# A change to a kernel

A Trainium2 kernel in Tile for eight cores. Each change is traced through the code before it is run; then its result is given, and at the end why.

## The inputs

From the reference program:

~~~python
kernel_name = 'mk_hybrid_d1_jaxref_r8_3efc69'
~~~

The reference program's inputs, by name, type and shape, before any split over the cores:

~~~text
L0_attn_a_x: bfloat16 [16, 256, 128]
L0_attn_a_Wq: bfloat16 [128, 128]
L0_attn_a_bq: bfloat16 [128]
L0_attn_a_Wk: bfloat16 [128, 128]
L0_attn_a_bk: bfloat16 [128]
L0_attn_a_Wv: bfloat16 [128, 128]
L0_attn_a_bv: bfloat16 [128]
L0_attn_a_Wo: bfloat16 [128, 128]
L0_attn_a_bo: bfloat16 [128]
L0_attn_a_nrope_freq: bfloat16 [1]
L0_attn_b_attn_w: bfloat16 [384, 128]
L0_attn_b_attn_b: bfloat16 [384]
L0_attn_b_out_w: bfloat16 [128, 128]
L0_attn_b_out_b: bfloat16 [128]
L0_ffn_w1_w: bfloat16 [512, 128]
L0_ffn_w1_s: bfloat16 [512]
L0_ffn_w2_w: bfloat16 [512, 128]
L0_ffn_w2_s: bfloat16 [512]
L0_ffn_h1_w: bfloat16 [512, 512]
L0_ffn_h1_s: bfloat16 [512]
L0_ffn_h2_w: bfloat16 [512, 512]
L0_ffn_h2_s: bfloat16 [512]
L0_ffn_w3_w: bfloat16 [128, 512]
L0_ffn_w3_s: bfloat16 [128]
~~~

## The kernel

This version passes the check below.

~~~python
import contextlib
import math
import numpy as np
import concourse.bass as bass
import concourse.tile as tile
from concourse import mybir
from concourse.libnrt import PhysicalAddress, get_dma_mask_from_physical, logical_to_physical_core_id
F32 = mybir.dt.float32
BF = mybir.dt.bfloat16
ACTF = mybir.ActivationFunctionType
ALU = mybir.AluOpType
PI = math.pi
EPS = 1e-5
BASE_FREQ = 10000.0
MIN_L = 1.0 - 17 / 100.0
SDT_L = (BASE_FREQ - MIN_L * BASE_FREQ) * 2.0
ROPE_SCALE = 2.0 * PI / 255.0
SET_EXP = "natural_log_exp_and_others"
SET_EXP_TANH = "exp_and_others"
SET_SILU = "silu_and_others"
SET_GELU = "gelu_and_others"
def input_shard_spec():
    c = ("core_a", "core_b", "hbm")
    spec = {"L0_attn_a_x": (c, None, None), "L0_attn_b_attn_w": (c, None), "L0_attn_b_out_w": (c, None)}
    c4 = ("core_a", "core_b")
    spec |= {"L0_ffn_h1_w": (c4, "hbm"), "L0_ffn_h2_w": (c4, "hbm"), "L0_ffn_w3_w": (None, c4)}
    spec |= {"L0_ffn_w1_w": (c4, None), "L0_ffn_w2_w": (c4, None)}
    for n in ("w1", "w2", "h1", "h2"):
        spec[f"L0_ffn_{n}_s"] = (c4,)
    return spec
def _consts():
    p = np.arange(128)
    d = p % 64
    spatial = d >= 32
    j = (d - 32) % 16
    c = np.zeros((128, 10), np.float32)
    c[:, 0] = np.where(spatial, -j / 16.0, 0.0)
    c[:, 1] = np.where(spatial, ROPE_SCALE, 0.0)
    for i in range(4):
        c[:, 2 + i] = p % 32 // 8 == i
        c[:, 6 + i] = p // 32 == i
    return c
def kernel(tc: tile.TileContext, ins: dict, outs: list) -> None:
    nc = tc.nc
    out = outs[0][:, :, :]
    PE, ACT, DVE, POOL = nc.tensor, nc.scalar, nc.vector, nc.gpsimd
    g = lambda n: ins["L0_" + n][tuple(slice(None) for _ in ins["L0_" + n].shape)]
    with contextlib.ExitStack() as es:
        cp = es.enter_context(tc.sbuf_pool(name="cp", bufs=1))
        wk = es.enter_context(tc.sbuf_pool(name="wk", bufs=2))
        pS = es.enter_context(tc.psum_pool(name="pS", bufs=4))
        pF = es.enter_context(tc.psum_pool(name="pF", bufs=3))
        pM = es.enter_context(tc.psum_pool(name="pM", bufs=1))
        def S_t(shape, dt=F32):
            return pS.tile(shape, dt, tag="S", name="psS")
        def F_t(shape, dt=F32):
            return pF.tile(shape, dt, tag="F", name="psF")
        Mb = pM.tile([128, 2, 256], F32, tag="M", name="psM")
        mc = [0]
        def M_t(shape, dt=F32):
            mc[0] += 1
            t = Mb[:, mc[0] % 2]
            if dt != F32:
                t = t.bitcast(dt)
            n = math.prod(shape[1:])
            t = t[0 : shape[0], 0:n]
            return t if len(shape) == 2 else t.rearrange("p (a b) -> p a b", b=shape[-1])
        def fill(ps, n):
            for _ in range(n):
                PE.matmul(ps, ones[:, 0:128], ones[:, 0:256], start=True, stop=True)
        last_act = [None]
        def chain(bi):
            if last_act[0] is not None:
                tc.add_manual_dep(
                    bi.ins, last_act[0],
                    mybir.DependencyInfo(mybir.DependencyClass.NoSync, mybir.DependencyReason.DATA),
                    reason="activation table order",
                )
            last_act[0] = bi.ins.name
            return bi
        act = lambda *a, **k: chain(ACT.activation(*a, **k))
        table = lambda n: chain(ACT.preload_act_table_set(n))
        table(SET_SILU)
        ident = cp.tile([128, 128], BF, name="ident")
        m01 = cp.tile([128, 128], BF, name="m01")
        ninf = cp.tile([128, 4, 128], BF, name="ninf")
        ones = cp.tile([128, 512], BF, name="ones")
        bpi = cp.tile([128, 2], F32, name="bpi")
        eps = cp.tile([128, 1], F32, name="eps")
        nhalf = cp.tile([128, 2], F32, name="nhalf")
        wrot = cp.tile([128, 2, 128], BF, name="wrot")
        zb = cp.tile([128, 4, 128], BF, name="zb")
        zo = cp.tile([128, 2, 128], BF, name="zo")
        tio = cp.tile([128, 2, 128], F32, name="tio")
        DVE.memset(ones[:, 0:128], 1.0)
        DVE.memset(ones[:, 128:512], 1.0)
        DVE.memset(zb[:], 0.0)
        POOL.affine_select(ident[:], ones[:, 0:128], pattern=[[1, 128]], compare_op=ALU.is_equal, fill=0.0, base=0, channel_multiplier=-1)
        DVE.memset(bpi[:, 0:1], -PI / 2)
        DVE.memset(bpi[:, 1:2], -PI / 4)
        DVE.memset(eps[:], EPS)
        DVE.memset(nhalf[:], -0.5)
        DVE.memset(wrot[:], 0.0)
        DVE.memset(zo[:], 0.0)
        POOL.iota(tio[:], pattern=[[1, 2], [2, 128]], base=0, channel_multiplier=0, allow_small_or_imprecise_dtypes=True)
        warm = F_t([128, 512])
        for _ in range(8):
            PE.matmul(warm[:], ones[:, 0:128], ones[:], start=True, stop=True)
        frq = cp.tile([128, 1], BF, name="frq")
        cst = cp.tile([128, 10], F32, name="cst")
        ctab = nc.inline_tensor(_consts(), name="ctab")
        xin = cp.tile([128, 2, 2, 128], BF, name="xin")
        wa = cp.tile([128, 4, 128], BF, name="wa")
        rows = cp.tile([1, 8, 128], BF, name="rows")
        rw = cp.tile([128, 7, 128], BF, name="rw")
        rb = cp.tile([64, 128], BF, name="rb")
        sc16 = cp.tile([128, 5], BF, name="sc16")
        wdma = lambda i, n: nc.sync.dma_start(out=wa[:, i], in_=g("attn_a_" + n)[:, :])
        rdma = lambda dst, n, eng=POOL: eng.dma_start(out=dst, in_=g(n)[:].unsqueeze(0))
        sdma = lambda c, n, eng: eng.dma_start(out=sc16[:, c : c + 1], in_=g(f"ffn_{n}_s")[:].unsqueeze(1))
        xv = g("attn_a_x").rearrange("b (p j) e -> b p j e", j=2)
        nc.sync.dma_start(out=frq[:], in_=g("attn_a_nrope_freq")[:].partition_broadcast(128))
        nc.sync.dma_start(out=xin[:, 0], in_=xv[0])
        nc.sync.dma_start(out=cst[:], in_=ctab[:, :])
        nc.sync.dma_start(out=xin[:, 1], in_=xv[1])
        rdma(zb[0:1, 0], "attn_a_bq")
        rdma(zb[0:1, 1], "attn_a_bk")
        nc.sync.dma_start(out=rw[:, 0], in_=g("ffn_w1_w")[:, :])
        sdma(0, "w1", nc.sync)
        wdma(0, "Wq")
        wdma(1, "Wk")
        rdma(rows[0:1, 2], "attn_a_bv", nc.sync)
        rdma(rows[0:1, 3], "attn_a_bo", nc.sync)
        nc.sync.dma_start(out=rw[:, 1], in_=g("ffn_w2_w")[:, :])
        sdma(1, "w2", nc.sync)
        nc.sync.dma_start(out=rw[:, 2:4], in_=g("ffn_h1_w").rearrange("p (k i) -> p k i", k=2))
        sdma(2, "h1", nc.sync)
        wdma(2, "Wv")
        wdma(3, "Wo")
        nc.sync.dma_start(out=rw[:, 4:6], in_=g("ffn_h2_w").rearrange("p (k i) -> p k i", k=2))
        sdma(3, "h2", nc.sync)
        nc.sync.dma_start(out=rw[:, 6], in_=g("ffn_w3_w")[:, :])
        sdma(4, "w3", nc.sync)
        nc.sync.dma_start(out=rb[0:48], in_=g("attn_b_attn_w")[:, :])
        nc.sync.dma_start(out=rb[48:64], in_=g("attn_b_out_w")[:, :])
        def late_loads():
            ab = g("attn_b_attn_b").rearrange("(o h c d) -> o c h d", o=1, c=3, d=8)
            for c in range(3):
                nc.sync.dma_start(out=rows[:, 5 + c].rearrange("o (h d) -> o h d", d=8), in_=ab[:, c])
            rdma(rows[0:1, 4], "attn_b_out_b", nc.sync)
        class Norm:
            def __init__(self, X):
                self.X = X
                self.mv = wk.tile([128, 2, 2], F32, name="mv")
                self.rs = wk.tile([128, 2], F32, name="rs")
            def st(self):
                self.t = wk.tile([128, 2, 6], F32, name="st")
                for j in range(2):
                    DVE.bn_stats(self.t[:, j], self.X[:, j])
            def agg(self):
                for j in range(2):
                    DVE.bn_aggr(self.mv[:, j], self.t[:, j])
            def rstd(self, on_act=False):
                self.agg()
                self.rsq(on_act)
            def rsq(self, on_act=False):
                mv, rs = self.mv, self.rs
                if on_act:
                    act(rs[:], mv[:, :, 1], ACTF.Ln, bias=eps[:])
                    act(rs[:], rs[:], ACTF.Exp, scale=-0.5)
                else:
                    DVE.tensor_scalar(rs[:], mv[:, :, 1], EPS, None, op0=ALU.add)
                    POOL.tensor_tensor(rs[:], rs[:], nhalf[:], op=ALU.pow)
            def norm(self):
                self.xn = wk.tile([128, 2, 128], BF, name="xn")
                for j in range(2):
                    DVE.tensor_scalar(
                        self.xn[:, j], self.X[:, j], self.mv[:, j, 0:1], self.rs[:, j : j + 1],
                        op0=ALU.subtract, op1=ALU.mult,
                    )
            def T1(self):
                self.tp = M_t([128, 2, 128], BF)
                for j in range(2):
                    PE.transpose(self.tp[:, j], self.xn[:, j], ident[:])
            def T2(self, natural=False):
                xT = wk.tile([128, 2, 128], BF, name="xT")
                if natural:
                    DVE.tensor_copy(xT[:].rearrange("p a b -> p (a b)").rearrange("p (t j) -> p j t", j=2), self.tp[:])
                else:
                    DVE.tensor_copy(xT[:], self.tp[:])
                return xT[:].rearrange("p a b -> p (a b)")
            def T(self, natural=False):
                self.T1()
                return self.T2(natural)
        mine = cp.tile([128, 960], BF, name="mine")
        PARTS = {"w": (0, 256), "h1": (256, 512), "h2": (512, 768), "b": (768, 960)}
        G = {n: cp.tile([128, 8, z - a], BF, name="g_" + n) for n, (a, z) in PARTS.items()}
        scf = cp.tile([128, 5], F32, name="scf")
        def w_scale(eng, c, a, z):
            eng.tensor_copy(scf[:, c : c + 1], sc16[:, c : c + 1])
            eng.tensor_scalar(rw[:, a:z], rw[:, a:z], scf[:, c : c + 1], 1.0, op0=ALU.mult, op1=ALU.mult)
        wps = {}
        def w_copy(n):
            a, z = PARTS[n]
            ACT.copy(mine[:, a:z], wps[n][:])
        def w_part(n, copy=True):
            a, z = PARTS[n]
            ps = wps[n] = S_t([128, z - a], BF)
            if n == "b":
                PE.transpose(ps[:, 0:128], rw[:, 6], ident[:])
                PE.transpose(ps[:, 128:192], rb[:], ident[0:64, 0:64])
            else:
                for i in range(2):
                    PE.transpose(ps[:, i * 128 : (i + 1) * 128], rw[:, a // 128 + i], ident[:])
            if copy:
                w_copy(n)
        def w_gather(cc):
            for i, (n, (a, z)) in enumerate(PARTS.items()):
                inc = cc.remote_dma_broadcast_einops(G[n][:], mine[:, a:z], remote_sem=cc.sems[i], repeat="R p f -> S p R f")
                cc.wait_inc(cc.sems[i], inc, acquire=[G[n][:]])
        def W(n, kt, o):
            if n[0] == "w":
                return G["w"][:, 2 * o, 0:128] if n == "w1" else G["w"][:, 2 * o, 128:256]
            return G[n][:, 2 * o + kt // 2, 128 * (kt % 2) : 128 * (kt % 2) + 128]
        w3T = lambda kt: G["b"][:, 2 * kt, 0:128]
        obT = lambda: G["b"][:, :, 176:192]
        Tb = cp.tile([128, 3, 128], BF, name="T_b")
        bcol = cp.tile([128, 8], BF, name="bcol")
        def bias_a():
            ps = M_t([128, 8])
            for i in (2, 3):
                PE.matmul(ps[:, i : i + 1], rows[0:1, i], ones[0:1, 0:1], start=True, stop=True)
            DVE.tensor_copy(bcol[:, 2:4], ps[:, 2:4])
        def bias_a2():
            pr = M_t([1, 128])
            PE.matmul(pr, bcol[:, 2:3], wa[:, 3], start=True, stop=False)
            PE.matmul(pr, bcol[:, 3:4], ident[:], start=False, stop=True)
            DVE.tensor_copy(zo[0:1, 0], pr)
        bqk = cp.tile([128, 2], F32, name="bqk")
        mq = cp.tile([128, 8, 256], BF, name="mq")
        def prep_T():
            for c in range(3):
                ACT.copy(
                    Tb[:, c].rearrange("p (r h d) -> p r h d", r=8, d=8),
                    G["b"][:, :, 128:176].rearrange("p r (h c d) -> p c r h d", h=2, c=3)[:, c],
                )
        def prep_b():
            ps = S_t([128, 4])
            for i, r in enumerate((7, 4, 5, 6)):
                PE.matmul(ps[:, i : i + 1], rows[0:1, r], ones[0:1, 0:1], start=True, stop=True)
            for i in range(8):
                POOL.tensor_scalar(mq[:, i], ones[:, 0:256], cst[:, 2 + i : 3 + i], 1.0, op0=ALU.mult, op1=ALU.mult)
            POOL.memset(ninf[:], 0.0)
            POOL.affine_select(ninf[:], ninf[:], pattern=[[0, 4], [1, 128]], compare_op=ALU.is_ge, fill=-1e30, base=0, channel_multiplier=-1)
            return ps
        def prep_b2(ps):
            DVE.tensor_copy(bcol[:, 4:6], ps[:, 0:2])
            DVE.tensor_copy(bqk[:], ps[:, 2:4])
        def prep_b3():
            pr = M_t([1, 128])
            PE.matmul(pr, bcol[:, 4:5], obT(), start=True, stop=False)
            PE.matmul(pr, bcol[:, 5:6], ident[:], start=False, stop=True)
            return pr
        sg = cp.tile([128, 4], F32, name="sg")
        s2 = cp.tile([128, 256], F32, name="s2")
        s4 = cp.tile([128, 256], F32, name="s4")
        c2 = cp.tile([128, 256], F32, name="c2")
        c4 = cp.tile([128, 256], F32, name="c4")
        CS = cp.tile([128, 2, 256], BF, name="CS")
        tv = tio[:].rearrange("p a b -> p (a b)")
        X0 = [xin[:, b] for b in range(2)]
        def rot(eng, dst, src):
            v = dst.rearrange("p i (h s d) -> p (i h) s d", h=2, s=4)
            s = src.rearrange("p i (h s d) -> p (i h) s d", h=2, s=4)
            eng.tensor_scalar(v[:, :, 2], s[:, :, 3], -1.0, None, op0=ALU.mult)
            eng.tensor_copy(v[:, :, 3], s[:, :, 2])
        RC = cp.tile([128, 72], F32, name="RC")
        rck = cp.tile([128, 72], F32, name="rck")
        cnt = cp.tile([128, 1], F32, name="cnt")
        cnb = cp.tile([128, 1], BF, name="cnb")
        flag = cp.tile([1, 1], mybir.dt.int32, name="flag")
        def check():
            DVE.tensor_scalar(rck[:], RC[:], 1e-25, None, op0=ALU.is_gt)
            DVE.scalar_tensor_tensor(rck[:], RC[:], 1e25, rck[:], op0=ALU.is_lt, op1=ALU.mult)
            DVE.reduce_sum(cnt[:], rck[:], axis=mybir.AxisListType.X)
            DVE.tensor_copy(cnb[:], cnt[:])
        def check2():
            ps = M_t([1, 2])
            PE.matmul(ps[:, 0:1], cnb[:], ones[:, 0:1], start=True, stop=True)
            DVE.tensor_scalar(flag[:], ps[:, 0:1], 128.0 * 72 - 0.5, None, op0=ALU.is_lt)
        def out_proj(oT, W, z, X, natural):
            ps = F_t([128, 2, 128])
            ov = oT.rearrange("p (t j) -> p j t", j=2) if natural else oT.rearrange("p (j t) -> p j t", j=2)
            for j in range(2):
                PE.matmul(ps[:, j], ones[:, 0:128], z, start=True, stop=False)
                PE.matmul(ps[:, j], ov[:, j], W, start=False, stop=True)
            def add():
                X1 = wk.tile([128, 2, 128], F32, name="X1", bufs=6)
                DVE.tensor_tensor(X1[:], ps[:], X[:], op=ALU.add)
                return X1
            return add
        class AttnA:
            def __init__(self, b, X):
                self.b, self.X, self.ln = b, X, Norm(X)
                self.pool = S_t if b else F_t
                self.ev, self.r = [], []
                self.V = wk.tile([128, 2, 2, 65], BF, name="Va")
                DVE.memset(self.V[:, :, :, 64:65], 1.0)
            def T1(self):
                self.ln.T1()
            def T2(self):
                self.xT = self.ln.T2()
            def qkb(self):
                self.pq = [self.pool([128, 2, 256]) for _ in range(2)]
                for i, ps in enumerate(self.pq):
                    for r in range(2):
                        PE.matmul(ps[:, r], zb[:, 2 * r + i], ones[:, 0:256], start=r == 0, stop=False)
            def qk(self):
                for i, ps in enumerate(self.pq):
                    for r, w in ((0, wa), (1, wrot)):
                        PE.matmul(ps[:, r], w[:, i], self.xT, start=False, stop=r == 1)
                    ev = wk.tile([128, 2, 256], BF, name=f"ev{i}")
                    chain(ACT.copy(ev[:], ps[:]))
                    self.ev.append(ev)
            def v(self):
                pv = self.pv = self.pool([128, 2, 2, 64])
                for kt in range(2):
                    PE.matmul(
                        pv[:, kt].rearrange("p h d -> p (h d)"), self.xT[:, kt * 128 : (kt + 1) * 128], wa[:, 2],
                        start=True, stop=True,
                    )
            def vc(self):
                chain(ACT.copy(self.V[:, :, :, 0:64], self.pv[:]))
            def rope(self):
                for ev in self.ev:
                    DVE.tensor_tensor(ev[:], ev[:], CS[:], op=ALU.mult)
                for i, ev in enumerate(self.ev):
                    r = wk.tile([128, 256], BF, name=f"qk{i}")
                    DVE.tensor_tensor(r[:], ev[:, 0], ev[:, 1], op=ALU.add)
                    self.r.append(r)
            def scores(self, h, pre=0):
                q, k = self.r
                if h == 0:
                    self.P = wk.tile([128, 2, 2, 256], BF, name="Pa")
                sp = self.pool([128, 2, 256])
                sl = slice(64 * h, 64 * h + 64)
                fill(sp[:, 0], pre)
                for kt in range(2):
                    PE.matmul(sp[:, kt], k[sl, kt * 128 : (kt + 1) * 128], q[sl, :], start=True, stop=True)
                act(self.P[:, h], sp[:], ACTF.Exp, scale=0.125)
            def av(self):
                po = self.pool([128, 2, 2, 65])
                for t in range(2):
                    for h in range(2):
                        for kt in range(2):
                            PE.matmul(
                                po[:, t, h], self.P[:, h, kt, t * 128 : (t + 1) * 128], self.V[:, kt, h],
                                start=kt == 0, stop=kt == 1,
                            )
                rc = RC[:, 4 * self.b : 4 * self.b + 4].rearrange("p (t h o) -> p t h o", t=2, o=1)
                DVE.reciprocal(rc, po[:, :, :, 64:65])
                self.rc, self.po = rc, po
            def div(self):
                rc, po = self.rc, self.po
                self.o = wk.tile([128, 4, 64], BF, name="oa")
                DVE.tensor_tensor(
                    self.o[:], po[:, :, :, 0:64].rearrange("p t h d -> p (t h) d"),
                    rc.rearrange("p t h o -> p (t h) o").to_broadcast([128, 4, 64]), op=ALU.mult,
                )
            def tr(self):
                tp = M_t([128, 2, 128], BF)
                for t in range(2):
                    PE.transpose(tp[:, t], self.o[:, 2 * t : 2 * t + 2].rearrange("p h d -> p (h d)"), ident[:])
                self.oT = wk.tile([128, 256], BF, name="oTa")
                DVE.tensor_copy(self.oT[:], tp[:].rearrange("p t q -> p (t q)"))
            def proj(self):
                return out_proj(self.oT[:], wa[:, 3], zo[:, 0], self.X, False)
        class Ffn:
            def __init__(self, b, X, pool, last=None):
                self.b, self.X, self.pool, self.last = b, X, pool, last
                self.tt, self.p2s, self.ss = {}, {}, {}
                self.p1, self.p2, self.ph, self.hs = [None] * 2, [None] * 2, {}, {}
                self.setX(X)
            def setX(self, X):
                self.X, self.ln = X, Norm(X)
            def T(self):
                self.xT = self.ln.T()
            def T1(self):
                self.ln.T1()
            def T2(self):
                self.xT = self.ln.T2()
            def pre(self, n):
                if self.p1[0] is None:
                    self.p1[0] = self.pool([128, 2, 256])
                fill(self.p1[0][:, 0], n)
            def up(self, hf, which=(0, 1), pool=None):
                if "h1" not in self.hs:
                    self.hs["h1"] = wk.tile([128, 4, 256], BF, name="h0")
                for n, ll in [(("w1", self.p1), ("w2", self.p2))[i] for i in which]:
                    if ll[hf] is None:
                        ll[hf] = (pool or self.pool)([128, 2, 256])
                    for oo in range(2):
                        o = 2 * hf + oo
                        PE.matmul(ll[hf][:, oo], W(n, 0, o), self.xT, start=True, stop=True)
            def si(self, o):
                hf, oo = divmod(o, 2)
                if oo == 0:
                    self.ss[hf] = wk.tile([128, 2, 256], BF, name="s0")
                act(self.ss[hf][:, oo], self.p1[hf][:, oo], ACTF.Silu)
            def mu(self, o):
                hf, oo = divmod(o, 2)
                DVE.tensor_tensor(self.hs["h1"][:, o], self.ss[hf][:, oo], self.p2[hf][:, oo], op=ALU.mult)
            def silu(self, hf):
                for oo in range(2):
                    self.si(2 * hf + oo)
                    self.mu(2 * hf + oo)
            def ta(self, hf):
                self.tt[hf] = wk.tile([128, 2, 256], F32, name="th")
                self.p2s[hf] = wk.tile([128, 2, 256], BF, name="p2h")
                act(self.tt[hf][:], self.p1[hf][:], ACTF.Tanh, scale=0.5)
                act(self.p2s[hf][:], self.p2[hf][:], ACTF.Copy, scale=0.5)
            def tm(self, hf):
                self.ss[hf] = wk.tile([128, 2, 256], BF, name="s1")
                DVE.scalar_tensor_tensor(self.ss[hf][:], self.tt[hf][:], 1.0, self.p1[hf][:], op0=ALU.add, op1=ALU.mult)
                DVE.tensor_tensor(self.hs["h1"][:, 2 * hf : 2 * hf + 2], self.ss[hf][:], self.p2s[hf][:], op=ALU.mult)
            def ps_of(self, n, hf):
                if (n, hf) not in self.ph:
                    self.ph[n, hf] = self.pool([128, 2, 256])
                return self.ph[n, hf]
            def mm(self, n, hf, kts=range(4)):
                ps = self.ps_of(n, hf)
                for kt in kts:
                    for oo in range(2):
                        PE.matmul(
                            ps[:, oo], W(n, kt, 2 * hf + oo), self.hs[n][:, kt],
                            start=kt == 0 and oo == 0, stop=kt == 3 and oo == 1,
                        )
            def mpre(self, n):
                fill(self.ps_of("h1", 0)[:, 0], n)
            def mm1(self, n, o, pool):
                ps = self.ph[n, o] = pool([128, 256])
                for kt in range(4):
                    PE.matmul(ps[:], W(n, kt, o), self.hs[n][:, kt], start=kt == 0, stop=kt == 3)
            def out_of(self, n):
                to = {"h1": "h2", "h2": "w3"}[n]
                if to not in self.hs:
                    self.hs[to] = wk.tile([128, 4, 256], BF, name="h_" + n)
                return self.hs[to]
            def gelu1(self, n, o):
                act(self.out_of(n)[:, o], self.ph[n, o][:], ACTF.Gelu)
            def gelu(self, n, hf):
                act(self.out_of(n)[:, 2 * hf : 2 * hf + 2], self.ph[n, hf][:], ACTF.Gelu)
            def w3a(self, kts=range(4)):
                if kts[0] == 0:
                    self.pw = self.pool([128, 2, 128])
                ps = self.pw
                for kt in kts:
                    for j in range(2):
                        PE.matmul(ps[:, j], self.hs["w3"][:, kt, j * 128 : (j + 1) * 128], w3T(kt), start=kt == 0 and j == 0, stop=kt == 3 and j == 1)
            def w3(self):
                self.w3a()
                return self.w3b()
            def w3b(self):
                ps = self.pw
                if self.last is not None:
                    return DVE.tensor_tensor(self.last, ps[:], self.X[:], op=ALU.add)
                X1 = wk.tile([128, 2, 128], F32, name="X1", bufs=6)
                DVE.tensor_tensor(X1[:], ps[:], self.X[:], op=ALU.add)
                return X1
        mb = m01[:].unsqueeze(1).to_broadcast([128, 4, 128])
        class AttnB:
            def __init__(self, b, X):
                self.b, self.X, self.ln, self.s0 = b, X, Norm(X), None
            def T(self):
                self.xT = self.ln.T(True)
            def qk(self):
                self.qm = wk.tile([128, 4, 256], BF, name="qm")
                self.P0 = wk.tile([128, 4, 4, 256], BF, name="P0")
                self.P1 = wk.tile([128, 4, 4, 128], BF, name="P1")
                self.kk = wk.tile([128, 256], BF, name="kb")
                self.qs = wk.tile([128, 256], BF, name="qs")
                self.km = wk.tile([128, 4, 256], BF, name="km")
                pk = F_t([128, 256])
                PE.matmul(pk[:], Tb[:, 1], self.xT, start=True, stop=True)
                pq = F_t([128, 256])
                PE.matmul(pq[:], Tb[:, 0], self.xT, start=True, stop=True)
                self.pk, self.pq = pk, pq
            def kq(self):
                DVE.tensor_scalar(self.kk[:], self.pk[:], bqk[:, 1:2], None, op0=ALU.add)
                DVE.tensor_scalar(self.qs[:], self.pq[:], bqk[:, 0:1], None, op0=ALU.add)
            def kq0(self):
                DVE.scalar_tensor_tensor(self.km[:, 0], self.pk[:], bqk[:, 1:2], mq[:, 4], op0=ALU.add, op1=ALU.mult)
                for half in range(2):
                    sl = slice(2 * half, 2 * half + 2)
                    DVE.scalar_tensor_tensor(
                        self.qm[:, sl], self.pq[:].unsqueeze(1).to_broadcast([128, 2, 256]), bqk[:, 0:1], mq[:, sl],
                        op0=ALU.add, op1=ALU.mult,
                    )
                DVE.tensor_scalar(self.kk[:], self.pk[:], bqk[:, 1:2], None, op0=ALU.add)
            def km_rest(self, a, z):
                DVE.tensor_tensor(
                    self.km[:, a:z], self.kk[:].unsqueeze(1).to_broadcast([128, z - a, 256]), mq[:, 4 + a : 4 + z], op=ALU.mult
                )
            def mask(self, which, half):
                sl = slice(2 * half, 2 * half + 2)
                dst, src, m = (self.km, self.kk, mq[:, 4:8]) if which else (self.qm, self.qs, mq[:, 0:4])
                DVE.tensor_tensor(dst[:, sl], src[:].unsqueeze(1).to_broadcast([128, 2, 256]), m[:, sl], op=ALU.mult)
            def v(self):
                pv = F_t([128, 2, 128])
                for kt in range(2):
                    PE.matmul(pv[:, kt], self.xT[:, kt * 128 : (kt + 1) * 128], Tb[:, 2], start=True, stop=True)
                self.V = wk.tile([128, 2, 16, 9], BF, name="Vb")
                POOL.memset(self.V[:, :, :, 8:9], 1.0)
                DVE.tensor_copy(self.V[:, :, :, 0:8], pv[:].rearrange("p t (h d) -> p t h d", d=8))
            def pre(self, n):
                self.s0 = S_t([128, 2, 256])
                fill(self.s0[:, 0], n)
            def pre2(self, n):
                fill(self.s0[:, 0], n)
            def s(self, n, pre=0):
                j, i2 = divmod(n, 3)
                k, qm = self.km[:, j], self.qm
                if i2 < 2:
                    ps = self.s0 if n == 0 and self.s0 is not None else S_t([128, 2, 256])
                    fill(ps[:, 0], pre)
                    last = self.b == 1 and n == 10
                    PE.matmul(ps[:], k[:, 0:128], qm[:, 2 * i2 : 2 * i2 + 2, :], start=True, stop=not last)
                    if last:
                        PE.matmul(ps[:, :, 0:128], ident[:], ninf[:, 0:2], start=False, stop=True)
                    act(self.P0[:, j, 2 * i2 : 2 * i2 + 2], ps[:], ACTF.Exp, scale=1.0 / math.sqrt(8.0))
                else:
                    ps = S_t([128, 4, 128])
                    fill(ps[:, 0:2], pre)
                    last = self.b == 1 and n == 11
                    PE.matmul(ps[:], k[:, 128:256], qm[:, :, 128:256], start=True, stop=not last)
                    if last:
                        PE.matmul(ps[:], ident[:], ninf[:], start=False, stop=True)
                    act(self.P1[:, j], ps[:], ACTF.Exp, scale=1.0 / math.sqrt(8.0))
            def m(self, n):
                j, i2 = divmod(n, 3)
                if i2 < 2:
                    pv0 = self.P0[:, j, 2 * i2 : 2 * i2 + 2, 0:128]
                    POOL.affine_select(pv0, pv0, pattern=[[0, 2], [1, 128]], compare_op=ALU.is_ge, fill=0.0, base=0, channel_multiplier=-1)
                else:
                    DVE.tensor_tensor(self.P1[:, j], self.P1[:, j], mb, op=ALU.mult)
            def av(self, j):
                if j == 0:
                    self.po = F_t([128, 2, 16, 9])
                po, P0, P1, V = self.po, self.P0, self.P1, self.V
                for i in range(4):
                    h = 4 * j + i
                    for t in range(2):
                        PE.matmul(po[:, t, h], P0[:, j, i, t * 128 : (t + 1) * 128], V[:, 0, h], start=True, stop=t == 0)
                        if t == 1:
                            PE.matmul(po[:, t, h], P1[:, j, i], V[:, 1, h], start=False, stop=True)
            def div(self, part=None):
                rc = RC[:, 8 + 32 * self.b : 40 + 32 * self.b].rearrange("p (t h o) -> p t h o", t=2, o=1)
                if part != 1:
                    DVE.reciprocal(rc, self.po[:, :, :, 8:9])
                if part != 0:
                    self.o = wk.tile([128, 2, 16, 8], BF, name="ob")
                    DVE.tensor_tensor(
                        self.o[:].rearrange("p t h d -> p (t h) d"),
                        self.po[:, :, :, 0:8].rearrange("p t h d -> p (t h) d"),
                        rc.rearrange("p t h o -> p (t h) o").to_broadcast([128, 32, 8]),
                        op=ALU.mult,
                    )
            def tr1(self):
                self.tp = M_t([128, 2, 128], BF)
                for t in range(2):
                    PE.transpose(self.tp[:, t], self.o[:, t].rearrange("p h d -> p (h d)"), ident[:])
            def tr2(self):
                self.oT = wk.tile([128, 256], BF, name="oTb")
                DVE.tensor_copy(self.oT[:], self.tp[:].rearrange("p t q -> p (t q)"))
            def tr(self):
                self.tr1()
                self.tr2()
            def proj(self):
                return out_proj(self.oT[:], obT(), zo[:, 1], self.X, True)
        def send_to_first(cc, sem, dst, src):
            for arm in tc.SwitchCoreId([mybir.EngineType.Pool]):
                me = arm.logical % 8
                phys = [
                    logical_to_physical_core_id(arm.logical - me + r, arm.node_id_4, trn_type="TRN2") for r in range(8)
                ]
                masks = [get_dma_mask_from_physical(p, phys[0]) for p in phys]
                pa = PhysicalAddress.from_phys(phys[0])
                cc.remote_dma(
                    dst[:, me], src, remote_sem=sem, pid=pa.pnc, routing_id=pa.rid, dma_engine_mask=masks[me],
                )
                if me == 0:
                    cc.wait_inc(sem, sum(bin(m).count("1") for m in masks), acquire=[dst])
        def safe_softmax(sc, scale):
            mx = wk.tile([128, 1], F32, name="s_mx")
            nm = wk.tile([128, 1], F32, name="s_nm")
            sm = wk.tile([128, 1], F32, name="s_sm")
            ex = wk.tile([128, 256], F32, name="s_ex")
            pn = wk.tile([128, 256], BF, name="s_pn")
            pT = wk.tile([128, 2, 128], BF, name="s_pT")
            DVE.reduce_max(mx[:], sc[:], axis=mybir.AxisListType.X)
            DVE.tensor_scalar(nm[:], mx[:], -scale, None, op0=ALU.mult)
            ACT.activation(ex[:], sc[:], ACTF.Exp, bias=nm[:], scale=scale)
            DVE.reduce_sum(sm[:], ex[:], axis=mybir.AxisListType.X)
            DVE.reciprocal(sm[:], sm[:])
            DVE.tensor_scalar(pn[:], ex[:], sm[:], None, op0=ALU.mult)
            tp = M_t([128, 2, 128], BF)
            for kt in range(2):
                PE.transpose(tp[:, kt], pn[:, kt * 128 : (kt + 1) * 128], ident[:])
            DVE.tensor_copy(pT[:], tp[:])
            return pT
        def safe_heads(a, H, q, k, V, scale, causal):
            d = 128 // H
            o = wk.tile([128, 2, 128], BF, name="s_o")
            for t in range(2):
                for h in range(H):
                    ps = S_t([128, 256])
                    PE.matmul(ps[:], q(h)[:, t * 128 : (t + 1) * 128], k(h), start=True, stop=True)
                    sc = wk.tile([128, 256], F32, name="s_sc")
                    DVE.tensor_copy(sc[:], ps[:])
                    if causal:
                        POOL.affine_select(
                            sc[:], sc[:], pattern=[[-1, 256]], compare_op=ALU.is_ge, fill=-10000.0 / scale,
                            base=128 * t, channel_multiplier=1,
                        )
                    pT = safe_softmax(sc, scale)
                    po = F_t([128, d])
                    for kt in range(2):
                        PE.matmul(po[:], pT[:, kt], V(kt, h), start=kt == 0, stop=kt == 1)
                    DVE.tensor_copy(o[:, t, h * d : (h + 1) * d], po[:])
            a.o = o[:].rearrange("p t (h d) -> p (t h) d", h=2) if H == 2 else o[:].rearrange("p t (h d) -> p t h d", h=H)
            a.tr()
            return a.proj()()
        def ffn_all(f):
            f.ln.st()
            f.ln.rstd()
            f.ln.norm()
            f.T()
            for hf in range(2):
                f.up(hf)
                f.silu(hf)
            for n in ("h1", "h2"):
                for hf in range(2):
                    f.mm(n, hf)
                    f.gelu(n, hf)
            return f.w3()
        def safe(b):
            a = A[b]
            q, k = a.r
            sl = lambda h: slice(64 * h, 64 * h + 64)
            X = safe_heads(a, 2, lambda h: q[sl(h), :], lambda h: k[sl(h), :], lambda kt, h: a.V[:, kt, h, 0:64], 0.125, False)
            X = ffn_all(Ffn(b, X, S_t))
            a = AttnB(b, X)
            a.ln.st()
            a.ln.rstd()
            a.ln.norm()
            a.T()
            a.qk()
            a.kq()
            for which in range(2):
                for half in range(2):
                    a.mask(which, half)
            a.v()
            X = safe_heads(
                a, 16, lambda h: a.qm[:, h % 4], lambda h: a.km[:, h // 4], lambda kt, h: a.V[:, kt, h, 0:8],
                1.0 / math.sqrt(8.0), True,
            )
            ys = wk.tile([128, 256], BF, name="s_y")
            ffn_all(Ffn(b, X, S_t, ys[:].rearrange("p (j e) -> p j e", j=2)))
            POOL.tensor_copy(y[:, b], ys[:])
        y = cp.tile([128, 2, 256], BF, name="y")
        every = cp.tile([128, 2, 8, 256], BF, name="every")
        ALL4 = {mybir.EngineType.DVE, mybir.EngineType.Pool, mybir.EngineType.PE, mybir.EngineType.Activation}
        pool_order = contextlib.ExitStack()
        pool_order.enter_context(tc.manual_schedule(engines=ALL4))
        act(sg[:, 0:1], frq[:], ACTF.Tanh, scale=0.5)
        A = [AttnA(b, X0[b]) for b in range(2)]
        DVE.tensor_scalar(sg[:, 0:1], sg[:, 0:1], 0.5 * SDT_L, 0.5 * SDT_L + MIN_L * BASE_FREQ, op0=ALU.mult, op1=ALU.add)
        POOL.tensor_tensor(sg[:, 1:2], sg[:, 0:1], cst[:, 0:1], op=ALU.pow)
        A[0].ln.st()
        A[0].ln.rstd()
        DVE.tensor_scalar(sg[:, 2:3], sg[:, 1:2], cst[:, 1:2], 0.5, op0=ALU.mult, op1=ALU.mult)
        DVE.tensor_scalar(sg[:, 3:4], sg[:, 1:2], cst[:, 1:2], 0.25, op0=ALU.mult, op1=ALU.mult)
        act(s2[:], tv, ACTF.Sin, bias=bpi[:, 0:1], scale=sg[:, 2:3])
        act(s4[:], tv, ACTF.Sin, bias=bpi[:, 1:2], scale=sg[:, 3:4])
        table(SET_EXP)
        A[1].ln.st()
        POOL.tensor_tensor(c2[:], s2[:], s2[:], op=ALU.mult)
        A[1].ln.agg()
        A[0].ln.norm()
        A[1].ln.rsq()
        rot(DVE, zb[0:1, 2:4], zb[0:1, 0:2])
        A[0].T1()
        A[0].qkb()
        rot(DVE, wrot[:], wa[:, 0:2])
        A[0].T2()
        A[0].qk()
        DVE.scalar_tensor_tensor(c4[:], s4[:], 4.0, s4[:], op0=ALU.mult, op1=ALU.mult)
        A[1].ln.norm()
        DVE.tensor_scalar(CS[:, 0], c2[:], 2.0, -1.0, op0=ALU.mult, op1=ALU.add)
        DVE.scalar_tensor_tensor(CS[:, 1], c4[:], -2.0, s2[:], op0=ALU.add, op1=ALU.mult)
        A[1].T1()
        A[1].qkb()
        A[1].T2()
        with tc.collective(replica_groups=[list(range(8))], shared_outs=[t[:] for t in G.values()], sems=4) as cc:
            w_scale(POOL, 0, 0, 1)
            w_scale(POOL, 1, 1, 2)
            w_scale(POOL, 2, 2, 4)
            w_scale(POOL, 3, 4, 6)
            w_scale(POOL, 4, 6, 7)
            A[1].qk()
            A[0].v()
            A[1].v()
            A[0].rope()
            A[0].vc()
            A[0].scores(0, 1)
            A[0].scores(1)
            w_part("w", False)
            A[1].rope()
            bias_a()
            A[1].scores(0, 4)
            A[1].scores(1)
            bias_a2()
            A[0].av()
            A[1].vc()
            w_copy("w")
            A[0].div()
            w_part("h1")
            A[0].tr()
            A[1].av()
            A[1].div()
            F0 = Ffn(0, A[0].proj()(), S_t)
            w_part("h2")
            w_part("b")
            w_gather(cc)
        POOL.affine_select(m01[:], ones[:, 0:128], pattern=[[1, 128]], compare_op=ALU.is_ge, fill=0.0, base=0, channel_multiplier=-1)
        late_loads()
        POOL.memset(every[:, 0], 0.0)
        F0.ln.st()
        F0.ln.rstd(True)
        table(SET_SILU)
        A[1].tr()
        F0.ln.norm()
        F0.pre(6)
        F1 = Ffn(1, A[1].proj()(), F_t)
        F0.pre(3)
        F0.T1()
        F0.pre(2)
        F0.T2()
        F1.ln.st()
        F1.ln.rstd()
        for i in range(2):
            for hf in range(2):
                F0.up(hf, [i])
        F0.silu(0)
        F0.silu(1)
        table(SET_GELU)
        F1.ln.norm()
        for kt in range(2):
            for hf in range(2):
                F0.mm("h1", hf, (kt,))
        F0.mm("h1", 0, (2, 3))
        F0.gelu("h1", 0)
        F0.mm("h1", 1, (2, 3))
        F0.gelu("h1", 1)
        F1.T()
        F0.mm("h2", 0, (0, 1))
        POOL.memset(every[:, 1], 0.0)
        F1.up(0, [0])
        F1.up(1, [0])
        F1.up(0, [1])
        F1.up(1, [1], S_t)
        for hf in range(2):
            F1.ta(hf)
            F1.tm(hf)
        F0.mm("h2", 0, (2, 3))
        F0.gelu("h2", 0)
        F0.mm("h2", 1)
        F0.gelu("h2", 1)
        pb = prep_b()
        prep_b2(pb)
        prep_T()
        F1.mm("h1", 0, (0, 1))
        B0 = AttnB(0, F0.w3())
        F1.mm("h1", 0, (2, 3))
        F1.gelu("h1", 0)
        B0.ln.st()
        B0.ln.rstd()
        F1.mm("h1", 1)
        F1.gelu("h1", 1)
        B0.ln.norm()
        F1.mm("h2", 0, (0, 1))
        F1.mm("h2", 1, (0, 1))
        F1.mm("h2", 0, (2, 3))
        F1.gelu("h2", 0)
        F1.mm("h2", 1, (2,))
        B0.T()
        F1.mm("h2", 1, (3,))
        B0.qk()
        F1.gelu("h2", 1)
        table(SET_EXP_TANH)
        pr = prep_b3()
        B0.pre(3)
        F1.w3a()
        B0.kq0()
        B0.s(0)
        B0.s(1)
        B0.km_rest(1, 2)
        B1 = AttnB(1, F1.w3b())
        B0.s(2)
        B0.km_rest(2, 4)
        B1.ln.st()
        B0.s(3)
        B1.ln.rstd()
        B0.v()
        B0.m(0)
        B0.m(1)
        B0.m(2)
        B0.m(3)
        DVE.tensor_copy(zo[0:1, 1], pr)
        B0.s(4, 1)
        B0.m(4)
        B0.s(5, 1)
        B1.ln.norm()
        B0.s(6, 1)
        B0.s(7)
        B0.s(8)
        B1.T()
        B0.m(5)
        B0.m(6)
        B0.m(7)
        B0.s(9)
        B1.qk()
        B1.kq()
        B0.av(0)
        B0.s(10)
        B1.mask(1, 0)
        B1.mask(0, 0)
        B0.s(11)
        B1.mask(0, 1)
        B0.m(8)
        B0.av(1)
        B1.v()
        B0.m(9)
        B0.m(10)
        B0.m(11)
        B1.mask(1, 1)
        B1.s(0, 3)
        B1.s(1, 1)
        B0.av(2)
        B1.s(2)
        B0.av(3)
        B0.div()
        B1.m(0)
        B1.s(3)
        B1.s(4)
        B0.tr()
        B1.m(1)
        B1.m(2)
        B1.s(5)
        B1.s(6)
        G0 = Ffn(0, B0.proj()(), S_t, y[:, 0].rearrange("p (j e) -> p j e", j=2))
        B1.s(7)
        B1.m(3)
        B1.m(4)
        G0.ln.st()
        B1.av(0)
        B1.s(8)
        B1.m(6)
        G0.ln.rstd()
        B1.m(5)
        B1.s(9)
        G0.ln.norm()
        B1.m(7)
        B1.m(8)
        B1.s(10)
        B1.s(11)
        table(SET_SILU)
        G0.pre(3)
        B1.av(1)
        B1.m(9)
        G0.T()
        G0.pre(2)
        B1.av(2)
        B1.av(3)
        B1.div()
        for i in range(2):
            for hf in range(2):
                G0.up(hf, [i])
        for o in range(4):
            G0.si(o)
        table(SET_GELU)
        B1.tr1()
        G0.mu(0)
        B1.tr2()
        G0.mm("h1", 0, (0,))
        X1 = B1.proj()
        G0.mm("h1", 1, (0,))
        G0.mu(1)
        for hf in range(2):
            G0.mm("h1", hf, (1,))
        G0.mu(2)
        G1 = Ffn(1, X1(), F_t, y[:, 1].rearrange("p (j e) -> p j e", j=2))
        G0.mu(3)
        G1.ln.st()
        G1.ln.rstd()
        G1.ln.norm()
        for hf in range(2):
            G0.mm("h1", hf, (2, 3))
            G0.gelu("h1", hf)
        table(SET_SILU)
        G0.mm("h2", 0, (0, 1))
        G0.mm("h2", 1, (0, 1))
        G1.T()
        G0.mm("h2", 0, (2, 3))
        G1.up(0, [0])
        G1.up(1, [0])
        G1.up(0, [1])
        G1.up(1, [1], S_t)
        for o in range(4):
            G1.si(o)
            G1.mu(o)
        table(SET_GELU)
        check()
        G0.mm("h2", 1, (2, 3))
        for kt in range(2):
            for hf in range(2):
                G1.mm("h1", hf, (kt,))
        for hf in range(2):
            G1.mm("h1", hf, (2, 3))
            G1.gelu("h1", hf)
        G0.gelu("h2", 0)
        G0.gelu("h2", 1)
        G1.mm("h2", 0, (0, 1))
        check2()
        G1.mm("h2", 0, (2, 3))
        G0.w3()
        fv = nc.values_load(flag[0:1, 0:1], min_val=0, max_val=1)
        G1.gelu("h2", 0)
        G1.mm1("h2", 2, F_t)
        G1.gelu1("h2", 2)
        G1.mm1("h2", 3, S_t)
        G1.gelu1("h2", 3)
        G1.w3a((0, 1, 2))
        G1.w3a((3,))
        y1 = G1.w3b()
        pool_order.close()
        last_act[0] = None
        with tc.If(fv > 0):
            for b in range(2):
                safe(b)
        ov = out.rearrange("(r b) (p j) e -> p b r (j e)", b=2, j=2)
        with tc.collective(replica_groups=[list(range(8))], shared_outs=[every[:]], sems=2) as cc:
            for b in range(2):
                send_to_first(cc, cc.sems[b], every[:, b], y[:, b])
        for b in range(2):
            bi = nc.sync.dma_start(out=ov[:, b], in_=every[:, b])
            if b == 0:
                tc.add_manual_dep(
                    bi.ins, y1.ins.name,
                    mybir.DependencyInfo(mybir.DependencyClass.Sync, mybir.DependencyReason.DATA),
                    reason="after the second send",
                )
~~~

## The check

Each version is built for the chip and then run in the instruction-level simulator with its race detector on. The run must end, and the outputs must be finite and agree with the reference within bounds. A version can fail by a data race, a semaphore race, a deadlock, NaN or inf, wrong values, a read of memory that it has not written, or a refusal by the build. The simulator fills memory that was never written with NaN and refuses most reads of bytes that still belong to an earlier tile. Tile gives a tile its slot at its first write; tiles of one tag take their slots in the order in which the code first writes them, while other ready work may be reordered; a deadlock over slots is found when the kernel is built.

## Change 1, to the kernel above

~~~diff
--- before.py
+++ after.py
@@ -496,7 +496,8 @@
                         self.qm[:, sl], self.pq[:].unsqueeze(1).to_broadcast([128, 2, 256]), bqk[:, 0:1], mq[:, sl],
                         op0=ALU.add, op1=ALU.mult,
                     )
-                DVE.tensor_scalar(self.kk[:], self.pk[:], bqk[:, 1:2], None, op0=ALU.add)
+            def kk0(self):
+                POOL.tensor_scalar(self.kk[:], self.pk[:], bqk[:, 1:2], 1.0, op0=ALU.add, op1=ALU.mult)
             def km_rest(self, a, z):
                 DVE.tensor_tensor(
                     self.km[:, a:z], self.kk[:].unsqueeze(1).to_broadcast([128, z - a, 256]), mq[:, 4 + a : 4 + z], op=ALU.mult
@@ -802,22 +803,22 @@
         B0.pre(3)
         F1.w3a()
         B0.kq0()
+        B0.kk0()
         B0.s(0)
         B0.s(1)
+        B1 = AttnB(1, F1.w3b())
         B0.km_rest(1, 2)
-        B1 = AttnB(1, F1.w3b())
         B0.s(2)
+        B1.ln.st()
         B0.km_rest(2, 4)
-        B1.ln.st()
         B0.s(3)
         B1.ln.rstd()
         B0.v()
         B0.m(0)
         B0.m(1)
         B0.m(2)
+        B0.s(4, 1)
         B0.m(3)
-        DVE.tensor_copy(zo[0:1, 1], pr)
-        B0.s(4, 1)
         B0.m(4)
         B0.s(5, 1)
         B1.ln.norm()
@@ -828,14 +829,15 @@
         B0.m(5)
         B0.m(6)
         B0.m(7)
+        DVE.tensor_copy(zo[0:1, 1], pr)
         B0.s(9)
+        B0.s(10)
         B1.qk()
         B1.kq()
-        B0.av(0)
-        B0.s(10)
+        B0.s(11)
         B1.mask(1, 0)
         B1.mask(0, 0)
-        B0.s(11)
+        B0.av(0)
         B1.mask(0, 1)
         B0.m(8)
         B0.av(1)
@@ -844,19 +846,19 @@
         B0.m(10)
         B0.m(11)
         B1.mask(1, 1)
-        B1.s(0, 3)
+        B1.s(0, 2)
         B1.s(1, 1)
         B0.av(2)
         B1.s(2)
+        B1.s(3)
         B0.av(3)
         B0.div()
         B1.m(0)
-        B1.s(3)
         B1.s(4)
+        B1.s(5)
         B0.tr()
         B1.m(1)
         B1.m(2)
-        B1.s(5)
         B1.s(6)
         G0 = Ffn(0, B0.proj()(), S_t, y[:, 0].rearrange("p (j e) -> p j e", j=2))
         B1.s(7)
~~~

### Trace

1. Hunks in the diff's order.
   - `kq0` loses its DVE write of `self.kk`. A new `kk0` does it as `POOL.tensor_scalar(self.kk[:], self.pk[:], bqk[:, 1:2], 1.0, op0=ALU.add, op1=ALU.mult)`.
   - `B0.kk0()` is called after `B0.kq0()`. `B1 = AttnB(1, F1.w3b())` and `B1.ln.st()` each move ahead of a `km_rest`. `B0.s(4, 1)` moves ahead of `B0.m(3)`.
   - The copy `zo[0:1, 1] <- pr` (tag M storage) moves behind `B1.T()` and the masks.
   - `B0.s(10)` and `B0.s(11)` (tag S) move earlier, and `B0.av(0)` (tag F) moves later.
   - `B1.s(0, 3)` becomes `B1.s(0, 2)`, and `B1.s(3)` and `B1.s(5)` move earlier.

2. Operands of the new instruction. `self.kk = wk.tile([128, 256], BF, name="kk"...)` is, in the code, `name="kb"` from `wk`, an SBUF pool. `bqk` is SBUF F32 [128, 2], written in `prep_b2`. `self.pk` comes from `pk = F_t([128, 256])`, and `F_t` returns `pF.tile(...)` where `pF` is `tc.psum_pool(name="pF", bufs=3)`. So the input tensor is a PSUM tile, [128, 256] F32.

3. Which engine runs it? `PE, ACT, DVE, POOL = nc.tensor, nc.scalar, nc.vector, nc.gpsimd`, so this is GpSimd with a fixed engine. It is not an engine-agnostic op that could be routed elsewhere. The Trainium skill, in "PSUM — Partial Sum Buffer", states that GpSimd has no PSUM read or write port and that any GpSimd op with a PSUM operand fails the back end's BIR verifier. The call is unconditional in the traced program: `B0.kk0()` stands directly in the body.

4. Does any printed GpSimd line already read PSUM, which would put that rule in doubt? `w_scale(POOL, ...)` reads `sc16`, `scf` and `rw`, all SBUF. `POOL.tensor_tensor(rs...)` uses `rs` and `nhalf`. `prep_b` reads `ones` and `cst`. `B.m` works on `P0`, and `c2` comes from `s2`. `POOL.memset(self.V...)` writes SBUF. The new line is the only one with a PSUM operand.

5. Could a slot deadlock be found earlier in the build? Tag F has 3 slots. Before the B0 scores the tiles are B0 `pk`, B0 `pq` and F1's `pw`. `B0.v` takes a fourth, which needs one of these three released, such as `pk` by its last reader, now `kk0` on Pool. That Pool op depends only on the `pk` matmul, and Pool has no queued op ahead of it that waits on `B0.v`. `B1.qk` can then take the slots of B0's `pq` (read in `kq0`) and `pw` (read in `w3b`). `B0.av(0)` can take `po` in the slot of `pv`, whose copy is in `B0.v`. `B1.v` follows `B1.kq`, which frees both B1 tiles. No cycle appears.

6. Tag S has 4 slots. `B0.s(9)`, `s(10)` and `s(11)` are each freed by an `Exp` on ACT, in the same order as the matmuls. ACT waits on nothing in between except these matmuls. B1's `s(0)` to `s(6)` behave likewise. No deadlock.

7. Are score operands written before their reads? `B0.s(3)` reads `km[:, 1]` from `km_rest(1, 2)`. `B0.s(6)` reads `km[:, 2]` from `km_rest(2, 4)`. Both precede. `B1.s(3)` to `s(5)` read `km[:, 1]`, made by `mask(1, 0)`, and `B1.s(6)` reads `km[:, 2]` from `mask(1, 1)`. `qm` needs `mask(0, 0)` and `mask(0, 1)`, both ahead of `B1.s(0, 2)`. `B0.av(0)` reads P0 and P1 of j=0, masked by `m(0)` to `m(2)`, earlier.

8. Can the later `zo` copy read an overwritten `pr`? `M_t` alternates halves of `Mb`. `prep_b3` takes one half and `B1.T()` the other. The next taker of the first half is `B0.tr()`, after the copy. The transposes of `B1.T()` may clear the bank's written bits, but they keep the data, and the accumulation into `pr` is already finished. `B0.proj()` reads `zo[:, 1]` after the copy. This move holds.

9. `B0.s(4, 1)` and `B0.m(3)` both concern `P0[:, 1]`: `m(3)` masks heads 0 to 1, while `s(4)` writes heads 2 to 3. The ranges are disjoint. `B1.s(0, 2)` only drops one filler matmul, and the real matmul with `start=True` overwrites the filler.

10. Weighing. The reordering closes at every place followed. The one fault is certain on every schedule: a GpSimd `tensor_scalar` whose input `self.pk` lies in PSUM. It should be met at the build, before any simulated value exists. The forecast is a refusal of that operand.

Verdict before the run: the build refuses it (chance of passing: 2 in 100).

### Result

The version was refused by the build.

~~~text
ValueError: I-675 (InstTensorScalarPtr): ins[0], tensor 'psF_651', is in PSUM, which the Pool engine (nc.gpsimd) cannot read or write, and the compiler refuses it. Issue this instruction on nc.vector or nc.scalar, or give it a tensor in SBUF
~~~

## Trying a fix

Steps 2 and 3 found this fault. The message's `psF_651` is a tile of `F_t`: here `self.pk`, the `ins[0]` of the `POOL.tensor_scalar` in `kk0`. The repair must supply an engine that reads PSUM; DVE takes the same operands and keeps `kk0` separate.

~~~diff
--- before.py
+++ after.py
@@ -498,5 +498,5 @@
                     )
             def kk0(self):
-                POOL.tensor_scalar(self.kk[:], self.pk[:], bqk[:, 1:2], 1.0, op0=ALU.add, op1=ALU.mult)
+                DVE.tensor_scalar(self.kk[:], self.pk[:], bqk[:, 1:2], 1.0, op0=ALU.add, op1=ALU.mult)
             def km_rest(self, a, z):
                 DVE.tensor_tensor(
~~~

DVE may read `self.pk`, and the product with 1.0 leaves the biased value unchanged. `kk0` stays ahead of both `km_rest` calls and waits only on the `pk` matmul, so the three F slots turn over as before. The refusal hid the reordered part, above all the later `pr` copy out of the bank of `Mb` and the earlier S tiles. The orders followed there close, so a second fault is unlikely. Chance of passing: 93 in 100.

The patched version passed the check.

The pass confirms that the PSUM operand on GpSimd was the only thing refused, and that the reordering passes with it gone; no hunk was tested alone, and the patched version was not run on a chip. The patch cures the fault but gives up the sum's move off DVE; ScalarE was another place. The forecast's "waits only on the `pk` matmul" is false: `kk0` also reads `bqk` and follows `kq0` on DVE.

## Why change 1 failed

One rule decides the case: GpSimd can neither read nor write PSUM. The message states it, and so does the Trainium skill's page "PSUM — Partial Sum Buffer". Before the change the same sum stood in `kq0` on VectorE, which may read PSUM, so the place of its input did not matter. The operands `self.kk` and `bqk` are in SBUF and were never at fault.

On a chip. The build refuses this version, so no program exists and nothing reaches a chip.

The trace in hindsight. The forecast was right, and by the real cause; steps 2 and 3 decided it. One clause of step 5 is false: the Pool op does not depend only on the `pk` matmul. It also reads `bqk`, which `prep_b2` writes with `DVE.tensor_copy(bqk[:], ps[:, 2:4])`. That copy stands earlier in the code and does not wait on `B0.v`, so it adds no cycle. Step 4's conclusion holds: every other printed `POOL` compute line takes only SBUF operands.

The refusal settled the operand question alone, since the failing version never ran. The patched version keeps every reordering of steps 5 to 9, with `kk0` on DVE in place of Pool, and there they passed the check together. No second fault showed.

To carry over. When a change moves an instruction to `nc.gpsimd`, adds one there or gives one there a new operand, trace each operand back to the pool that made its tile. One operand in PSUM is enough for the build to refuse the kernel.
